# A change to a kernel

A Trainium2 kernel in raw Bass. Each change is traced through the code before it is run; then its result is given, and at the end why.

## The inputs

From the reference program:

~~~python
kernel_name = 'mk_flamingo_gated_d2_seqx_r8_33f818'
~~~

The reference program's inputs, by name, type and shape:

~~~text
x: float32 [64, 64, 128]
ctx_1024: float32 [64, 64, 128]
g_xattn: float32 [2]
g_ffn: float32 [2]
L0_xattn_Wg: float32 [128, 8]
L0_xattn_bg: float32 [8]
L0_xattn_W1: float32 [8, 128, 512]
L0_xattn_b1: float32 [8, 512]
L0_xattn_W2: float32 [8, 512, 128]
L0_xattn_b2: float32 [8, 128]
L0_ffn_gate_w: float32 [32, 128]
L0_ffn_gate_bias: float32 [32]
L0_ffn_w_gate: float32 [32, 64, 128]
L0_ffn_w_up: float32 [32, 64, 128]
L0_ffn_w_down: float32 [32, 128, 64]
L0_ffn_sh_gate: float32 [128, 128]
L0_ffn_sh_up: float32 [128, 128]
L0_ffn_sh_down: float32 [128, 128]
L1_xattn_W_Q: float32 [128, 128]
L1_xattn_b_Q: float32 [128]
L1_xattn_W_K: float32 [128, 128]
L1_xattn_b_K: float32 [128]
L1_xattn_W_V: float32 [128, 128]
L1_xattn_b_V: float32 [128]
L1_xattn_W_O: float32 [128, 128]
L1_xattn_b_O: float32 [128]
L1_ffn_W1: float32 [512, 128]
L1_ffn_b1: float32 [512]
L1_ffn_W2: float32 [128, 512]
L1_ffn_b2: float32 [128]
~~~

## The kernel

This version passes the check below. Parts that the changes do not touch are left out, as marked.

~~~python
from contextlib import ExitStack
import concourse.bass as bass
from concourse import mybir
F32 = mybir.dt.float32
F16 = mybir.dt.float16
I32 = mybir.dt.int32
U32 = mybir.dt.uint32
ALU = mybir.AluOpType
ACT = mybir.ActivationFunctionType
AX = mybir.AxisListType
P = 128
CT = 512
JT = CT // P
WSCALE = 64.0
EPS = 1e-5
SEQ = 64
HEADS, DK = 16, 8
ROUTED_SCALE = 2.5
ROWS = 256
TOP = 2
class Chain:
    def __init__(self, eng, sem):
        self.eng, self.sem, self.n = eng, sem, 0
    def __call__(self, ins):
        ins.then_inc(self.sem, 1)
        self.n += 1
        return ins
    def sync(self):
        self.eng.wait_ge(self.sem, self.n)
# ... lines 30 to 34 left out
def at_least(eng, sem, count):
    if isinstance(count, int) and count <= 0:
        return
    eng.wait_ge(sem, count)
class Norm:
    def __init__(self, name, sb, sem):
        self.stats = sb(name + "_stats", [P, JT, 6], F32)
# ... lines 42 to 52 stand in the diff
        self.lo_ready = sem(name + "_lo_ready")
def build_flamingo(nc, x_d, ctxT_d, g_xattn_d, g_ffn_d, wg_d, bg_d, w1_d, b1_d, w2_d, b2_d,
# ... lines 55 to 57 left out
    NT, NC = T // P, T // CT
    E8, FC = 8, 4
    E32, PAIRS = 32, 16
    NP = PAIRS + 1
    GROUPS, PER_GROUP, TOP_GROUPS = 8, 4, 4
    NTILE = T * TOP // ROWS + E8
# ... lines 64 to 69 stand in the diff
            return ctx.enter_context(nc.sbuf_tensor(name, shape, dt))
        def sem(name):
            return ctx.enter_context(nc.semaphore(name))
        x_sb = sb("x_sb", [P, NT, P], F32)
        w1 = sb("w1", [P, 2, E8 * FC * P], F16)
# ... lines 75 to 77 left out
        wdn = sb("wdn", [P, 2, NP * P], F16)
# ... lines 79 to 96 left out
        fb1_col = sb("fb1_col", [P, FC], F32)
        fb2_4 = sb("fb2_4", [P, JT, P], F32)
# ... lines 99 to 109 left out
        headmask = sb("headmask", [P, 4], F32)
# ... lines 111 to 130 left out
        nB, nC, nD = (Norm(n, sb, sem) for n in ("B", "C", "D"))
        cx = {}
        for s in ("C",):
            cx[s] = dict(f=sb(f"cx{s}_f", [P, CT], F32), hi=sb(f"cx{s}_hi", [P, CT], F16),
                         lo=sb(f"cx{s}_lo", [P, CT], F16), loaded=sem(f"cx{s}_loaded"),
                         hi_ready=sem(f"cx{s}_hi_ready"), lo_ready=sem(f"cx{s}_lo_ready"))
# ... lines 137 to 143 left out
        a_yg = stage[:, 1, 0:TOP * CT].rearrange("p (k j d) -> p k j d", k=TOP, d=P)
# ... lines 145 to 150 left out
        a_tw = sb("a_tw", [P, TOP, NT], F32)
# ... lines 152 to 163 left out
        a_gathered = sem("a_gathered")
# ... lines 165 to 184 left out
        a_r_ready = sem("a_r_ready")
        a_hh_ready = sem("a_hh_ready")
# ... lines 187 to 192 stand in the diff
        b_scb = sb("b_scb", [P, JT * GROUPS, 2, 2], F32)
        b_mx = sb("b_mx", [P, JT * GROUPS, 2], F32)
# ... lines 195 to 206 left out
        b_comb = sb("b_comb", [P, JT, E32], F32)
        b_cT = sb("b_cT", [2 * E32, CT], F16)
# ... lines 209 to 216 stand in the diff
        b_comb_ready = sem("b_comb_ready")
        b_combT_ready = sem("b_combT_ready")
        b_ch_ready = sem("b_ch_ready")
        b_cl_ready = sem("b_cl_ready")
# ... lines 221 to 223 left out
        b_u_used = sem("b_u_used")
        b_act_ready = sem("b_act_ready")
        b_ah_ready = sem("b_ah_ready")
        b_al_ready = sem("b_al_ready")
        b_down_done = sem("b_down_done")
        b_yT_ready = sem("b_yT_ready")
        b_y_ready = sem("b_y_ready")
        b_x_done = sem("b_x_done")
# ... lines 232 to 234 left out
        c_k = sb("c_k", [P, CT], F32)
        c_kh = sb("c_kh", [P, CT], F16)
        c_kl = sb("c_kl", [P, CT], F16)
        c_km = sb("c_km", [P, 2, 4, CT], F16)
# ... lines 239 to 252 left out
        c_k_ready = sem("c_k_ready")
        c_km_ready = sem("c_km_ready")
        c_vp_ready = sem("c_vp_ready")
        c_v_ready = sem("c_v_ready")
        c_s_ready = sem("c_s_ready")
        c_shift_ready = sem("c_shift_ready")
        c_exp_ready = sem("c_exp_ready")
        c_pT_ready = sem("c_pT_ready")
        c_pT_copied = sem("c_pT_copied")
# ... lines 262 to 267 left out
        c_y_used = sem("c_y_used")
        c_x_done = sem("c_x_done")
        d_g = w2[:, 0, :].bitcast(F32).rearrange("p (k t) -> p k t", k=FC)
        d_gh = w2[:, 1, 0:FC * CT].rearrange("p (k t) -> p k t", k=FC)
        d_gl = w2[:, 1, FC * CT:].rearrange("p (k t) -> p k t", k=FC)
# ... lines 273 to 281 stand in the diff
        ctx_half = (a_r[:, :, :, :].rearrange("p b k t -> p (b k t)"),
                    c_km[:, :, :, :].rearrange("p h r t -> p (h r t)").bitcast(F32))
# ... lines 284 to 303 left out
        ps4 = ctx.enter_context(nc.psum_tensor("ps4", [P, 4, 512], F32))
        ps2 = ctx.enter_context(nc.psum_tensor("ps2", [P, 2, 512], F32))
        ps_out = ctx.enter_context(nc.psum_tensor("ps_out", [P, 512], F32))
# ... lines 307 to 325 left out
        ] + [(gbias_bc[:, j, :], gate_bias_d.partition_broadcast(P)) for j in range(JT)] \
          + [(bv_bc[:, :], bv_d.partition_broadcast(P))] \
          + [(bo4[:, j, :], bo_d.partition_broadcast(P)) for j in range(JT)] \
          + [(fb2_4[:, j, :], fb2_d.partition_broadcast(P)) for j in range(JT)]
        N_CONST = 13
        GX0, GF0, GX1, GF1 = 0, 2, 1, 3
        def xt(c, j):
# ... lines 333 to 338 stand in the diff
        def upto(c):
            return max(0, min(c, NC)) if isinstance(c, int) else c
# ... lines 341 to 361 left out
        nB.used = (b_gu_ready, NP)
        nC.used, nD.used = (c_qp_ready, 1), (d_h_ready, FC)
# ... lines 364 to 369 left out
        def _(sp):
# ... lines 371 to 395 left out
            for half in range(2):
                sp.wait_ge(a_scattered[half], 16 * TOP * JT * NC // 2)
# ... lines 398 to 404 left out
            def load_ctx(s, c):
                at_least(sp, cx[s]["hi_ready"], c)
                at_least(sp, cx[s]["lo_ready"], c)
                sp.dma_start(cx[s]["f"][:, :], ctxT_d[:, bass.ds(c * CT, CT)]).then_inc(cx[s]["loaded"], 16)
            def store(c):
                sp.wait_ge(d_x_ready, c + 1)
                sp.dma_start(out_dram[:, bass.ds(c * JT, JT), :], x_out[:, :, :]).then_inc(stored, 16)
# ... lines 412 to 420 left out
        def _(pool):
            steps = [0]
            def step(ins):
                ins.then_inc(pool_step, 1)
# ... lines 425 to 452 left out
            pool.tensor_tensor(headmask[:, :], hm[:, 0, :], hm[:, 1, :], ALU.add).then_inc(const_ready, 1)
# ... lines 454 to 460 left out
            step(pool.memset(c_vbd[:, :, :, :, :], 0.0))
            pool.memset(c_vbd[0:SEQ, :, :, 0, DK:V9], 1.0).then_inc(const_ready, 1)
            pool.memset(c_vbd[SEQ:P, :, :, 1, DK:V9], 1.0).then_inc(const_ready, 1)
# ... lines 464 to 473 stand in the diff
            def take_indices(c, slot, idx, ready, count):
                indices.restart()
                at_least(pool, ready, count)
                indices(pool.tensor_copy(idx_now[:, slot, :, :], idx[:, :, bass.ds(c * JT, JT)]))
# ... lines 478 to 505 left out
            def gather(c, k, j):
                if (k, j) == (0, 0):
# ... lines 508 to 529 stand in the diff
            def split_hi(n):
# ... lines 531 to 538 left out
            for c in range(NC):
                act.wait_ge(a_xn_ready, c + 1)
                if c >= 2:
                    act.wait_ge(a_scattered[c % 2], 16 * TOP * JT * (c // 2))
                act.activation(a_hl16[:, c % 2, :, 0:P], a_xn[:, :, :], ACT.Copy).then_inc(a_xhi_ready, 1)
# ... lines 544 to 547 left out
            act.wait_ge(small_loaded, 16 * len(SMALL))
# ... lines 549 to 554 stand in the diff
                at_least(act, n.lo_ready, c)
                act.activation(n.hi[:, :], ps_misc[:, :], ACT.Copy).then_inc(n.hi_ready, 1)
            def ctx_hi(s, c):
# ... lines 558 to 560 left out
                act.activation(cx[s]["hi"][:, :], cx[s]["f"][:, :], ACT.Copy).then_inc(cx[s]["hi_ready"], 1)
            def copy_T(k, m):
                act.wait_ge(a_T_ready, k + 1)
                at_least(act, a_h_ready, 2 * (k - 1))
                act.activation(a_xT[:, m % 2, :, :], T16[m % 2], ACT.Copy).then_inc(a_xT_ready, 1)
            def relu(turn, k, m):
# ... lines 567 to 573 left out
                for f in range(FC):
                    if f % 2 == 0:
                        act.wait_ge(a_h_ready, k * 2 + (f // 2 + 1))
                    act.activation(a_r[:, m % 2, f, :], h_bank(m, f), ACT.Relu,
                                   bias=b1T[:, bass.ds(expert * FC + f, 1)], scale=1.0 / WSCALE)\
# ... lines 579 to 584 stand in the diff
                act.activation(b_th[:, :], ps_misc[:, 0:JT * E32], ACT.Tanh, scale=0.5 / WSCALE)\
                   .then_inc(b_score_ready, 1)
            def comb_hi(c):
                act.wait_ge(b_combT_ready, c + 1)
                at_least(act, b_gu_ready, NP * c)
# ... lines 590 to 592 left out
            def silu(c, e):
                act.wait_ge(b_g_ready, NP * c + e + 1)
                at_least(act, b_u_used, NP * c + max(e - 1, 0))
                act.activation(b_silu[:, e % 2, :], ps4[:, e % 2, :], ACT.Silu, scale=1.0 / WSCALE)\
# ... lines 597 to 604 stand in the diff
                act.activation(b_yT[:, :], ps_out[:, :], ACT.Copy).then_inc(b_yT_ready, 1)
            def query(c):
                act.wait_ge(c_qp_ready, c + 1)
                at_least(act, c_ql_ready, c)
                at_least(act, c_s_ready, BP * c)
                scale = DK ** -0.5 / WSCALE
# ... lines 611 to 613 left out
            def key(c):
# ... lines 615 to 617 left out
                act.activation(c_kh[:, :], ps_misc[:, :], ACT.Identity, bias=bk_col[:, 0:1],
                               scale=1.0 / WSCALE).then_inc(c_k_ready, 1)
            def exps(c, p):
                act.wait_ge(c_shift_ready, BP * c + p + 1)
                act.activation(c_p[:, p % 2, :], c_p[:, p % 2, :], ACT.Exp).then_inc(c_exp_ready, 1)
            def probs_copy(c, p):
                act.wait_ge(c_pT_ready, BP * c + p + 1)
                at_least(act, c_o_ready, BP * c + p - 1)
                act.activation(c_pT[:, p % 2, :, :], ps2[:, :, :].rearrange("p a (h t) -> p (a h) t", t=P),
                               ACT.Copy).then_inc(c_pT_copied, 1)
            def o_hi(c):
# ... lines 629 to 631 left out
                act.activation(c_oh[:, :], ps_misc[:, :], ACT.Copy).then_inc(c_oh_ready, 1)
# ... lines 633 to 640 stand in the diff
            def body(i):
                B, C, D = i, i - 1, i - 2
                for e in range(NP):
                    if has(B):
                        silu(B, e)
# ... lines 646 to 685 stand in the diff
            chain = Chain(dve, dve_chain)
            TT, TS, STT = dve.tensor_tensor, dve.tensor_scalar, dve.scalar_tensor_tensor
# ... lines 688 to 696 left out
            def ternary():
# ... lines 698 to 710 left out
                for k, w in enumerate((wt1, wt2)):
                    STT(out=w[:, :], in0=tern[:, k, :], scalar=tern_hs[:, k:k + 1], in1=tern_neg[:, k, :],
                        op0=ALU.is_gt, op1=ALU.subtract).then_inc(tern_ready, 1)
            def norm(n, c):
# ... lines 715 to 731 stand in the diff
                TT(n.lo[:, :], ps_misc[:, :], n.hi[:, :], ALU.subtract).then_inc(n.lo_ready, 1)
            def ctx_lo(s, c):
                dve.wait_ge(cx[s]["hi_ready"], c + 1)
                at_least(dve, cx[s]["used"][0], cx[s]["used"][1] * c)
                TT(cx[s]["lo"][:, :], cx[s]["f"][:, :], cx[s]["hi"][:, :], ALU.subtract)\
                    .then_inc(cx[s]["lo_ready"], 1)
# ... lines 738 to 751 left out
            def a_choose():
# ... lines 753 to 761 left out
                TT(a_m2, a_m16, a_m1, ALU.subtract).then_inc(a_chosen_ready, 1)
# ... lines 763 to 768 left out
            def a_weights():
                for k, m in enumerate((a_m1, a_m2)):
                    pick(a_v[:, k, :], a_logits, m)
                TT(a_e2[:, :], a_v[:, 1, :], a_v[:, 0, :], ALU.subtract).then_inc(a_shift_ready, 1)
# ... lines 773 to 825 left out
            def a_tables():
# ... lines 827 to 843 left out
                TS(tile_expert[:, :], a_tab[0:1, 0, :], float(E8 - 1), None, ALU.min).then_inc(a_table_ready, 1)
# ... lines 845 to 866 left out
            def hidden_split(k, m):
                dve.wait_ge(a_r_ready, k * FC + FC)
# ... lines 869 to 873 left out
            def result(turn, k, m, expert):
                dve.wait_ge(a_o_ready, k + 1)
                at_least(dve, a_y_stored[m % 2], turn * (16 * PER // 2) + 16 * (m // 2))
                STT(out=a_y[:, m % 2, :, :], in0=ps2[:, m % 2, 0:2 * P].rearrange("p (h d) -> p h d", d=P),
                    scalar=1.0 / WSCALE,
                    in1=b2_bc[:, bass.ds(expert * P, P)].unsqueeze(1).to_broadcast([P, 2, P]),
                    op0=ALU.mult, op1=ALU.add).then_inc(a_y_ready, 1)
            def tile(turn, k, m):
                if is_first(k):
                    hidden_split(0, 0)
# ... lines 884 to 902 stand in the diff
            a_norm_stats(0)
# ... lines 904 to 914 left out
            for odd, rows in ((0, slice(0, SEQ)), (1, slice(SEQ, P))):
                src = bv_bc[rows, :].rearrange("p (n o k) -> p n o k", o=2, k=DK)[:, :, odd, :]
                chain(dve.tensor_copy(bv8[rows, :].rearrange("p (b n k) -> p b n k", b=NB, k=DK),
                                      src.unsqueeze(1).to_broadcast([SEQ, NB, HEADS // 2, DK])))
            ternary()
# ... lines 920 to 927 stand in the diff
                dve.wait_ge(b_score_ready, c + 1)
                chain(TS(b_sc[:, :, :], b_th[:, :].rearrange("p (j e) -> p j e", e=E32), 0.5, 0.5,
                         ALU.mult, ALU.add))
                chain.sync()
                chain(TT(b_scb[:, :, :, :].rearrange("p (j g) a b -> p j (g a b)", j=JT), b_sc[:, :, :],
                         gbias_bc[:, :, :], ALU.add))
                chain.sync()
                a, b = b_scb[:, :, :, 0], b_scb[:, :, :, 1]
                chain(TT(b_mx[:, :, :], a, b, ALU.max))
                chain(TT(b_mn[:, :, :], a, b, ALU.min))
                chain.sync()
                chain(TT(b_t1[:, :], b_mx[:, :, 0], b_mx[:, :, 1], ALU.max))
                chain(TT(b_t2[:, :], b_mx[:, :, 0], b_mx[:, :, 1], ALU.min))
                chain(TT(b_t3[:, :], b_mn[:, :, 0], b_mn[:, :, 1], ALU.max))
                chain.sync()
                chain(TT(b_t2[:, :], b_t2[:, :], b_t3[:, :], ALU.max))
                chain.sync()
                chain(TT(b_gs[:, :, :].rearrange("p j g -> p (j g)"), b_t1[:, :], b_t2[:, :], ALU.add))
                chain.sync()
            def route_mask(c):
                rank8(b_gs[:, :, :])
                chain(TS(b_gm[:, :, :], rk[:, :, :], TOP_GROUPS - 0.5, None, ALU.is_lt))
                chain.sync()
                scb = b_scb[:, :, :, :].rearrange("p g a b -> p g (a b)")
                chain(TT(b_masked[:, :, :].rearrange("p j (g k) -> p (j g) k", k=PER_GROUP), scb,
                         b_gm[:, :, :].rearrange("p j g -> p (j g)").unsqueeze(2).to_broadcast([P, G4, PER_GROUP]),
                         ALU.mult))
                chain.sync()
# ... lines 956 to 974 left out
            def comb_lo(c):
                dve.wait_ge(b_ch_ready, c + 1)
                at_least(dve, b_gu_ready, NP * c)
                STT(out=b_cT[E32:2 * E32, :], in0=ps_misc[0:E32, :], scalar=ROUTED_SCALE, in1=b_cT[0:E32, :],
                    op0=ALU.mult, op1=ALU.subtract).then_inc(b_cl_ready, 1)
            def pair(c, e):
                n = NP * c + e
                dve.wait_ge(b_silu_ready, n + 1)
                dve.wait_ge(b_gu_ready, n + 1)
                TT(b_su[:, e % 2, :], ps4[:, 2 + e % 2, :], b_silu[:, e % 2, :], ALU.mult).then_inc(b_u_used, 1)
                dve.wait_ge(b_u_used, n + 1)
                at_least(dve, b_al_ready, NP * c + max(e - 1, 0))
                TT(b_act[:, e % 2, :], ps2[:, e % 2, :], b_su[:, e % 2, :], ALU.mult).then_inc(b_act_ready, 1)
            def b_update(c):
                dve.wait_ge(b_y_ready, c + 1)
                STT(out=xchunk(c), in0=ps_misc[:, :].rearrange("p (j d) -> p j d", d=P),
                    scalar=tgs[:, GF0:GF0 + 1], in1=xchunk(c), op0=ALU.mult, op1=ALU.add).then_inc(b_x_done, 1)
            def query_lo(c):
# ... lines 993 to 1008 stand in the diff
                for odd, rows in ((0, slice(0, SEQ)), (1, slice(SEQ, P))):
                    out = c_vbd[rows, :, :, odd, 0:DK].rearrange("p b n k -> p (b n) k")
                    last = STT(out=out, in0=ps_misc[rows, :].rearrange("p (n k) -> p n k", k=DK),
# ... lines 1012 to 1014 left out
            def shift(c, p):
                s = ps4[:, :, 0:4 * SEQ].rearrange("p q (r s) -> p q r s", s=SEQ)
                dve.wait_ge(c_s_ready, BP * c + p + 1)
                m = c_max[:, :].rearrange("p (q r) -> p q r", r=4)
                chain(dve.tensor_reduce(m, s, AX.X, ALU.max))
                chain.sync()
                at_least(dve, c_pT_ready, BP * c + p - 1)
                TT(c_p[:, p % 2, :].rearrange("p (q r s) -> p q r s", q=4, r=4), s,
                   m.unsqueeze(3).to_broadcast([P, 4, 4, SEQ]), ALU.subtract).then_inc(c_shift_ready, 1)
            def heads_norm(c, p):
                dve.wait_ge(c_o_ready, BP * c + p + 1)
                o = ps_out[:, 0:HEADS * V9].rearrange("p (h k) -> p h k", k=V9)
                chain(dve.reciprocal(c_rec[:, :].unsqueeze(2), o[:, :, DK:V9]))
                chain.sync()
                if p == 0:
                    at_least(dve, c_oT_ready, c)
                TT(c_on[:, p, :, :], o[:, :, 0:DK], c_rec[:, :].unsqueeze(2).to_broadcast([P, HEADS, DK]),
                   ALU.mult).then_inc(c_on_ready, 1)
            def o_lo(c):
                dve.wait_ge(c_oh_ready, c + 1)
                at_least(dve, c_y_ready, c)
                TT(c_ol[:, :], ps_misc[:, :], c_oh[:, :], ALU.subtract).then_inc(c_ol_ready, 1)
            def c_update(c):
                dve.wait_ge(c_y_ready, c + 1)
                STT(out=c_y[:, :, :], in0=ps_out[:, :].rearrange("p (j d) -> p j d", d=P), scalar=1.0 / WSCALE,
                    in1=bo4[:, :, :], op0=ALU.mult, op1=ALU.add).then_inc(c_y_used, 1)
# ... lines 1041 to 1060 stand in the diff
            route_groups(0)
            route_mask(0)
            route_top(0)
            comb_lo(0)
            def body(i):
# ... lines 1066 to 1131 stand in the diff
            def split_mm(out, w, x, start=True, stop=True):
                pe.matmul(out, w[0], x[0], start=start, stop=False)
                pe.matmul(out, w[0], x[1], start=False, stop=False)
                return pe.matmul(out, w[1], x[0], start=False, stop=stop)
            def wpart(w, k):
                return w[:, 0, k * P:(k + 1) * P], w[:, 1, k * P:(k + 1) * P]
# ... lines 1138 to 1146 left out
            def norm_T(n, c):
                misc_use(n.lo_ready, c + 1)
                pe.wait_ge(n.xn_ready, c + 1)
                transpose4(ps_misc, n.xn).then_inc(n.xT_ready, 1)
# ... lines 1151 to 1162 left out
            pe.matmul(ps2[:, 1, 0:NT * E8], ones16[:, 0:P], m16, start=True, stop=True).then_inc(a_counts_ready, 1)
# ... lines 1164 to 1213 left out
            def route(c):
                misc_use(b_score_ready, c + 1)
                pe.wait_ge(nB.hi_ready, c + 1)
                pe.wait_ge(nB.lo_ready, c + 1)
                for j in range(JT):
                    t = slice(j * P, (j + 1) * P)
                    out = ps_misc[:, j * E32:(j + 1) * E32]
                    g = wgate[:, 0, E8:E8 + E32], wgate[:, 1, E8:E8 + E32]
                    split_mm(out, (nB.hi[:, t], nB.lo[:, t]), g, stop=False)
                    last = pe.matmul(out, nB.lo[:, t], g[1], start=False, stop=True)
                last.then_inc(b_route_ready, 1)
# ... lines 1225 to 1228 left out
                    last = pe.transpose(ps_misc[0:E32, j * P:(j + 1) * P], b_comb[:, j, :], ident[:, :])
                last.then_inc(b_combT_ready, 1)
# ... lines 1231 to 1244 stand in the diff
                else:
                    last = pe.matmul(ps2[:, e % 2, :], unscale16[:, :], ones16[0:1, :], start=True, stop=True)
                last.then_inc(b_gu_ready, 1)
# ... lines 1248 to 1258 stand in the diff
                pe.wait_ge(b_yT_ready, c + 1)
                for j in range(JT):
# ... lines 1261 to 1263 left out
            def query(c):
                misc_use(c_q_ready, c + 1)
                pe.wait_ge(nC.hi_ready, c + 1)
                split_mm(ps_misc[:, :], wpart(watt, 0), (nC.hi[:, :], nC.lo[:, :])).then_inc(c_qp_ready, 1)
            def key(c):
                misc_use(c_k_ready, c + 1)
                pe.wait_ge(cx["C"]["hi_ready"], c + 1)
                pe.wait_ge(cx["C"]["lo_ready"], c + 1)
                split_mm(ps_misc[:, :], wpart(watt, 1), (cx["C"]["hi"][:, :], cx["C"]["lo"][:, :]))\
                    .then_inc(c_kp_ready, 1)
            def values(c):
                misc_use(c_v_ready, c + 1)
                for b in range(NB):
                    t = slice(b * SEQ, (b + 1) * SEQ)
                    for odd in range(2):
# ... lines 1279 to 1281 left out
                        last = split_mm(out, (cx["C"]["hi"][:, t], cx["C"]["lo"][:, t]), w)
                last.then_inc(c_vp_ready, 1)
            def scores(c, i, p):
                if p == 0:
# ... lines 1286 to 1292 stand in the diff
                    for q in range(4):
                        rows = slice(32 * q, 32 * q + 32)
                        out = ps4[half * SEQ:half * SEQ + SEQ, q, 0:4 * SEQ]
                        last = split_mm(out, (c_qh[rows, t], c_ql[rows, t]),
                                        (c_km[rows, 0, :, t], c_km[rows, 1, :, t]))
                last.then_inc(c_s_ready, 1)
            def probs_T(c, i, p):
                pe.wait_ge(c_exp_ready, BP * c + p + 1)
# ... lines 1301 to 1307 left out
            def weighted(c, i, p):
                pe.wait_ge(c_pT_copied, BP * c + p + 1)
# ... lines 1310 to 1316 stand in the diff
                        o = h * 2 * V9
                        last = pe.matmul(ps_out[half * SEQ:half * SEQ + SEQ, o:o + 2 * V9],
# ... lines 1319 to 1322 left out
            def o_T(c):
                misc_use(c_ol_ready, c + 1)
                pe.wait_ge(c_on_ready, BP * (c + 1))
# ... lines 1326 to 1329 left out
            def project(c):
                pe.wait_ge(c_oh_ready, c + 1)
                pe.wait_ge(c_ol_ready, c + 1)
                for j in range(JT):
# ... lines 1334 to 1358 stand in the diff
            comb_T(0)
            def body(i):
                B, C, D = i, i - 1, i - 2
                if not isinstance(i, int):
# ... lines 1363 to 1412 stand in the diff
                body(i)
            misc[:] = [(b_cl_ready, LOOP[1] + 1)]
# ... lines 1415 to 1457 left out
~~~

## The check

Each version is built for the chip and then run in the instruction-level simulator with its race detector on. The run must end, and the outputs must be finite and agree with the reference within bounds. A version can fail by a data race, a semaphore race, a deadlock, NaN or inf, wrong values, a read of memory that it has not written, or a refusal by the build. The simulator fills memory that was never written with NaN and refuses most reads of bytes that still belong to an earlier tile.

## Change 1, to the kernel above

~~~diff
--- before.py
+++ after.py
@@ -42,11 +42,14 @@
         self.mean_var = sb(name + "_mean_var", [P, JT, 2], F32)
         self.var_eps = sb(name + "_var_eps", [P, JT], F32)
         self.rstd = sb(name + "_rstd", [P, JT], F32)
+        self.neg_mean = sb(name + "_neg_mean", [P, JT], F32)
+        self.offset = sb(name + "_offset", [P, JT], F32)
         self.xn = sb(name + "_xn", [P, JT, P], F32)
         self.hi = sb(name + "_hi", [P, CT], F16)
         self.lo = sb(name + "_lo", [P, CT], F16)
         self.var_ready = sem(name + "_var_ready")
         self.rstd_ready = sem(name + "_rstd_ready")
+        self.offset_ready = sem(name + "_offset_ready")
         self.xn_ready = sem(name + "_xn_ready")
         self.xT_ready = sem(name + "_xT_ready")
         self.hi_ready = sem(name + "_hi_ready")
@@ -64,6 +67,7 @@
     XROWS = T * TOP + ROWS
     NB = CT // SEQ
     BP = NB // 2
+    LAG = 3
     V9 = DK + 1
     with ExitStack() as ctx:
         def sb(name, shape, dt):
@@ -187,6 +191,8 @@
         a_hl_ready = sem("a_hl_ready")
         a_o_ready = sem("a_o_ready")
         a_y_ready = sem("a_y_ready")
+        a_weighed = sem("a_weighed")
+        a_half_added = sem("a_half_added")
         a_x_done = sem("a_x_done")
         b_th = sb("b_th", [P, JT * E32], F32)
         b_sc = sb("b_sc", [P, JT, E32], F32)
@@ -209,8 +215,8 @@
         b_silu = sb("b_silu", [P, 2, CT], F32)
         b_su = sb("b_su", [P, 2, CT], F32)
         b_act = sb("b_act", [P, 2, CT], F32)
-        b_ah = sb("b_ah", [P, 3, CT], F16)
-        b_al = sb("b_al", [P, 3, CT], F16)
+        b_ah = sb("b_ah", [P, LAG + 1, CT], F16)
+        b_al = sb("b_al", [P, LAG + 1, CT], F16)
         b_yT = sb("b_yT", [P, CT], F32)
         b_route_ready = sem("b_route_ready")
         b_score_ready = sem("b_score_ready")
@@ -273,9 +279,10 @@
         d_y = a_r4[:, 2, :].rearrange("p (j d) -> p j d", d=P)
         x_out = a_r4[:, 3, :].rearrange("p (j d) -> p j d", d=P)
         d_h_ready = sem("d_h_ready")
-        d_g_ready = sem("d_g_ready")
+        d_gh_ready = sem("d_gh_ready")
         d_gl_ready = sem("d_gl_ready")
         d_y_ready = sem("d_y_ready")
+        d_y_used = sem("d_y_used")
         d_x_ready = sem("d_x_ready")
         stored = sem("stored")
         H = 2048
@@ -333,6 +340,7 @@
             return x_sb[:, bass.ds(c * JT + j, 1), :].rearrange("p a d -> p (a d)")
         def xchunk(c):
             return x_sb[:, bass.ds(c * JT, JT), :]
+        S_CTX, S_NORM_C, S_TC, S_Q, S_K, S_V, S_NORM_D, S_TD, S_WEIGH = 2, 0, 3, 6, 8, 12, 12, 15, 12
         LOOP = (3, NC - 1)
         def has(c):
             return not isinstance(c, int) or 0 <= c < NC
@@ -464,10 +472,13 @@
             def rstd(n, c):
                 pool.wait_ge(n.var_ready, c + 1)
                 pool.tensor_tensor(n.rstd[:, :], n.var_eps[:, :], half_pow[:, :], ALU.pow).then_inc(n.rstd_ready, 1)
+                pool.wait_ge(n.rstd_ready, c + 1)
+                pool.tensor_tensor(n.offset[:, :], n.neg_mean[:, :], n.rstd[:, :], ALU.mult)\
+                    .then_inc(n.offset_ready, 1)
             def low_part(c, e):
                 pool.wait_ge(b_ah_ready, NP * c + e + 1)
-                at_least(pool, b_down_done, NP * c + max(e - 2, 0))
-                pool.tensor_tensor(b_al[:, e % 3, :], b_act[:, e % 2, :], b_ah[:, e % 3, :],
+                at_least(pool, b_down_done, NP * c + max(e - LAG, 0))
+                pool.tensor_tensor(b_al[:, e % (LAG + 1), :], b_act[:, e % 2, :], b_ah[:, e % (LAG + 1), :],
                                    ALU.subtract).then_inc(b_al_ready, 1)
             pool.wait_ge(const_ready, N_CONST)
             indices = Chain(pool, a_idx_now_ready)
@@ -508,22 +519,29 @@
                     take_indices(c, 0, idx_y, a_x_done, c)
                 at = bass.IndirectOffsetOnAxis(ap=idx_now[:, 0, k, j:j + 1], axis=0)
                 pool.indirect_dma_start(a_yg[:, k, j, :], None, y_slots, at).then_inc(a_gathered, 16)
+            def gelu_lo(c, k):
+                pool.wait_ge(d_gh_ready, FC * c + k + 1)
+                at_least(pool, d_y_ready, c)
+                pool.tensor_tensor(d_gl[:, k, :], d_g[:, k, :], d_gh[:, k, :], ALU.subtract).then_inc(d_gl_ready, 1)
             for j in range(JT):
                 for k in range(TOP):
                     gather(0, k, j)
             rstd(nB, 0)
             def body(i):
                 for e in range(NP):
-                    if e == 0 and has(i - 1):
-                        rstd(nC, i - 1)
-                    if e < TOP * JT and has(i + 1):
-                        gather(i + 1, e % TOP, e // TOP)
-                    if e == 9 and has(i - 2):
-                        rstd(nD, i - 2)
-                    if e == 15 and has(i + 1):
-                        rstd(nB, i + 1)
                     if has(i):
                         low_part(i, e)
+                    if e == S_NORM_C and has(i - 1):
+                        rstd(nC, i - 1)
+                    if e == S_NORM_D and has(i - 2):
+                        rstd(nD, i - 2)
+                    if 2 <= e < 2 + TOP * JT and has(i + 1):
+                        gather(i + 1, (e - 2) % TOP, (e - 2) // TOP)
+                if has(i + 1):
+                    rstd(nB, i + 1)
+                if has(i - 2):
+                    for k in range(FC):
+                        gelu_lo(i - 2, k)
             run_pipeline(pool, body)
         @block.scalar
         def _(act):
@@ -549,6 +567,13 @@
             act.activation(tg[:, :], gates[:, :], ACT.Tanh).then_inc(tanh_ready, 1)
             act.activation(bqs_col[:, :], bq_col[:, :], ACT.Copy, scale=DK ** -0.5).then_inc(tanh_ready, 1)
             act.wait_ge(tanh_ready, 2)
+            def normalise(n, c):
+                act.wait_ge(n.offset_ready, c + 1)
+                at_least(act, n.xT_ready, c)
+                for j in range(JT):
+                    last = act.activation(n.xn[:, j, :], xt(c, j), ACT.Identity, bias=n.offset[:, j:j + 1],
+                                          scale=n.rstd[:, j:j + 1])
+                last.then_inc(n.xn_ready, 1)
             def norm_hi(n, c):
                 act.wait_ge(n.xT_ready, c + 1)
                 at_least(act, n.used[0], n.used[1] * c)
@@ -579,6 +604,12 @@
                        .then_inc(a_r_ready, 1)
             run_tiles(act, relu)
             act.wait_ge(a_o_ready, NTILE)
+            def weigh(c, k):
+                act.wait_ge(a_gathered, 16 * TOP * JT * (c + 1))
+                for j in range(JT):
+                    last = act.activation(a_yg[:, k, j, :], a_yg[:, k, j, :], ACT.Copy,
+                                          scale=a_tw[:, k, bass.ds(c * JT + j, 1)])
+                last.then_inc(a_weighed, 1)
             def score(c):
                 act.wait_ge(b_route_ready, c + 1)
                 at_least(act, b_comb_ready, c)
@@ -597,8 +628,8 @@
                    .then_inc(b_silu_ready, 1)
             def act_hi(c, e):
                 act.wait_ge(b_act_ready, NP * c + e + 1)
-                at_least(act, b_down_done, NP * c + max(e - 2, 0))
-                act.activation(b_ah[:, e % 3, :], b_act[:, e % 2, :], ACT.Copy).then_inc(b_ah_ready, 1)
+                at_least(act, b_down_done, NP * c + max(e - LAG, 0))
+                act.activation(b_ah[:, e % (LAG + 1), :], b_act[:, e % 2, :], ACT.Copy).then_inc(b_ah_ready, 1)
             def b_copy(c):
                 act.wait_ge(b_down_done, NP * (c + 1))
                 at_least(act, b_y_ready, c)
@@ -633,8 +664,13 @@
             def gelu(c, k):
                 act.wait_ge(d_h_ready, FC * c + k + 1)
                 at_least(act, d_gl_ready, FC * (c - 1) + k + 1)
-                act.activation(d_g[:, k, :], ps4[:, k, :], ACT.Gelu, bias=fb1_col[:, k:k + 1])\
-                   .then_inc(d_g_ready, 1)
+                at_least(act, d_y_ready, c)
+                act.activation(d_g[:, k, :], ps4[:, k, :], ACT.Gelu, bias=fb1_col[:, k:k + 1])
+                act.activation(d_gh[:, k, :], ps4[:, k, :], ACT.Gelu, bias=fb1_col[:, k:k + 1])\
+                   .then_inc(d_gh_ready, 1)
+            for k in range(TOP):
+                weigh(0, k)
+            normalise(nB, 0)
             norm_hi(nB, 0)
             score(0)
             comb_hi(0)
@@ -646,40 +682,51 @@
                         if e >= 1:
                             act_hi(B, e - 1)
                     if has(C):
-                        if e == 1:
+                        if e == S_CTX:
                             ctx_hi("C", C)
-                        if e == 4:
+                        if e == S_NORM_C + 1:
+                            normalise(nC, C)
+                        if e == S_TC:
                             norm_hi(nC, C)
-                        if e == 6:
+                        if e == S_Q:
                             query(C)
-                        if e == 8:
+                        if e == S_K:
                             key(C)
-                    if e == 14 and has(D):
-                        norm_hi(nD, D)
+                    if has(D):
+                        if e == S_NORM_D + 1:
+                            normalise(nD, D)
+                        if e == S_TD:
+                            norm_hi(nD, D)
+                    if has(B + 1) and e in (S_WEIGH, S_WEIGH + 2):
+                        weigh(B + 1, (e - S_WEIGH) // 2)
                 if has(B):
                     act_hi(B, NP - 1)
                     b_copy(B)
                 if has(C):
                     exps(C, 0)
                 if has(B + 1):
-                    norm_hi(nB, B + 1)
+                    normalise(nB, B + 1)
                 if has(C):
                     exps(C, 1)
                     probs_copy(C, 0)
                 if has(B + 1):
-                    score(B + 1)
+                    norm_hi(nB, B + 1)
                 if has(C):
                     exps(C, 2)
                     probs_copy(C, 1)
+                if has(B + 1):
+                    score(B + 1)
+                if has(C):
                     exps(C, 3)
                     probs_copy(C, 2)
                     probs_copy(C, 3)
+                if has(D):
+                    for k in range(FC):
+                        gelu(D, k)
+                if has(C):
                     o_hi(C)
                 if has(B + 1):
                     comb_hi(B + 1)
-                if has(D):
-                    for k in range(FC):
-                        gelu(D, k)
             run_pipeline(act, body)
         @block.vector
         def _(dve):
@@ -715,17 +762,13 @@
                 for j in range(JT):
                     chain(dve.bn_stats(n.stats[:, j, :], xt(c, j)))
                 chain.sync()
+                at_least(dve, n.xn_ready, c)
                 for j in range(JT):
                     chain(dve.bn_aggr(n.mean_var[:, j, :], n.stats[:, j, :]))
                 chain.sync()
+                TS(n.neg_mean[:, :].unsqueeze(2), n.mean_var[:, :, 0:1], -1.0, None, ALU.mult)
                 TS(n.var_eps[:, :].unsqueeze(2), n.mean_var[:, :, 1:2], EPS, None, ALU.add)\
                     .then_inc(n.var_ready, 1)
-                dve.wait_ge(n.rstd_ready, c + 1)
-                at_least(dve, n.xT_ready, c)
-                for j in range(JT):
-                    last = TS(n.xn[:, j, :], xt(c, j), n.mean_var[:, j, 0:1], n.rstd[:, j:j + 1],
-                              ALU.subtract, ALU.mult)
-                last.then_inc(n.xn_ready, 1)
             def norm_lo(n, c):
                 dve.wait_ge(n.hi_ready, c + 1)
                 at_least(dve, n.used[0], n.used[1] * c)
@@ -884,19 +927,13 @@
                 if tile_exists(k + 1):
                     hidden_split(k + 1, m + 1)
                 result(turn, k, m, dve.value_load(tile_expert[0:1, bass.ds(k, 1)], min_val=0, max_val=E8 - 1))
-            def combine(c, k):
-                if k == 0:
-                    dve.wait_ge(a_gathered, 16 * TOP * JT * (c + 1))
-                for j in range(JT):
-                    t = c * JT + j
-                    ins = STT(out=xt(c, j), in0=a_yg[:, k, j, :],
-                              scalar=a_tw[:, k, bass.ds(t, 1)], in1=xt(c, j), op0=ALU.mult, op1=ALU.add)
-                    if k == 0:
-                        chain(ins)
-                if k == 0:
-                    chain.sync()
-                else:
-                    ins.then_inc(a_x_done, 1)
+            def combine(c):
+                for k in range(TOP):
+                    dve.wait_ge(a_weighed, TOP * c + (k + 1))
+                    if k == 1:
+                        dve.wait_ge(a_half_added, c + 1)
+                    STT(out=xchunk(c), in0=a_yg[:, k, :, :], scalar=1.0, in1=xchunk(c), op0=ALU.mult,
+                        op1=ALU.add).then_inc((a_half_added, a_x_done)[k], 1)
             dve.wait_ge(const_ready, N_CONST)
             a_choose()
             a_places()
@@ -920,8 +957,6 @@
             dve.wait_ge(tern_ready, 2)
             chain.restart()
             run_tiles(dve, tile)
-            combine(0, 0)
-            combine(0, 1)
             G4 = JT * GROUPS
             G4 = JT * GROUPS
             def route_groups(c):
@@ -993,16 +1028,21 @@
                 dve.wait_ge(c_q_ready, c + 1)
                 at_least(dve, c_s_ready, BP * c)
                 TT(c_ql[:, :], c_q[:, :], c_qh[:, :], ALU.subtract).then_inc(c_ql_ready, 1)
-            def key_masks(c):
-                dve.wait_ge(c_k_ready, c + 1)
-                at_least(dve, c_s_ready, BP * c)
-                chain(TT(c_kl[:, :], c_k[:, :], c_kh[:, :], ALU.subtract))
-                for r in range(4):
-                    chain(TS(c_km[:, 0, r, :], c_kh[:, :], headmask[:, r:r + 1], None, ALU.mult))
-                chain.sync()
-                for r in range(4):
-                    last = TS(c_km[:, 1, r, :], c_kl[:, :], headmask[:, r:r + 1], None, ALU.mult)
-                last.then_inc(c_km_ready, 1)
+            def key_masks(c, step):
+                if step == 0:
+                    dve.wait_ge(c_k_ready, c + 1)
+                    at_least(dve, c_s_ready, BP * c)
+                    chain(TT(c_kl[:, :], c_k[:, :], c_kh[:, :], ALU.subtract))
+                    for r in range(2):
+                        chain(TS(c_km[:, 0, r, :], c_kh[:, :], headmask[:, r:r + 1], None, ALU.mult))
+                if step == 1:
+                    for r in range(2, 4):
+                        chain(TS(c_km[:, 0, r, :], c_kh[:, :], headmask[:, r:r + 1], None, ALU.mult))
+                    chain.sync()
+                if step == 2:
+                    for r in range(4):
+                        last = TS(c_km[:, 1, r, :], c_kl[:, :], headmask[:, r:r + 1], None, ALU.mult)
+                    last.then_inc(c_km_ready, 1)
             def values(c):
                 dve.wait_ge(c_vp_ready, c + 1)
                 at_least(dve, c_o_ready, BP * c)
@@ -1041,20 +1081,15 @@
                 dve.wait_ge(c_y_used, c + 1)
                 STT(out=xchunk(c), in0=c_y[:, :, :], scalar=tg[:, GX1:GX1 + 1], in1=xchunk(c), op0=ALU.mult,
                     op1=ALU.add).then_inc(c_x_done, 1)
-            def gelu_split(c, k):
-                dve.wait_ge(d_g_ready, FC * c + k + 1)
-                if k == 0:
-                    at_least(dve, d_y_ready, c)
-                chain(dve.tensor_copy(d_gh[:, k, :], d_g[:, k, :]))
-                chain.sync()
-                TT(d_gl[:, k, :], d_g[:, k, :], d_gh[:, k, :], ALU.subtract).then_inc(d_gl_ready, 1)
             def d_update(c):
                 dve.wait_ge(d_y_ready, c + 1)
-                chain(TT(d_y[:, :, :], ps_out[:, :].rearrange("p (j d) -> p j d", d=P), fb2_4[:, :, :], ALU.add))
-                chain.sync()
+                TT(d_y[:, :, :], ps2[:, 0, :].rearrange("p (j d) -> p j d", d=P), fb2_4[:, :, :], ALU.add)\
+                    .then_inc(d_y_used, 1)
+                dve.wait_ge(d_y_used, c + 1)
                 at_least(dve, stored, 16 * c)
                 STT(out=x_out[:, :, :], in0=d_y[:, :, :], scalar=tg[:, GF1:GF1 + 1], in1=xchunk(c), op0=ALU.mult,
                     op1=ALU.add).then_inc(d_x_ready, 1)
+            combine(0)
             dve.wait_ge(a_x_done, 1)
             norm(nB, 0)
             norm_lo(nB, 0)
@@ -1066,66 +1101,66 @@
                 B, C, D = i, i - 1, i - 2
                 chain.restart()
                 for e in range(NP):
+                    if e == S_NORM_C and has(C):
+                        dve.wait_ge(b_x_done, C + 1)
+                    if e == S_NORM_D and has(D):
+                        dve.wait_ge(c_x_done, D + 1)
+                    if has(B):
+                        pair(B, e)
                     if has(C):
-                        if e == 0:
-                            dve.wait_ge(b_x_done, C + 1)
+                        if e == S_NORM_C:
                             norm(nC, C)
-                        if e == 2:
+                        if e == S_CTX:
                             ctx_lo("C", C)
-                        if e == 4:
+                        if e == S_TC:
                             norm_lo(nC, C)
-                        if e == 6:
+                        if e == S_Q:
                             query_lo(C)
-                        if e == 8:
-                            key_masks(C)
-                        if e == 11:
+                        if S_K <= e < S_K + 3:
+                            key_masks(C, e - S_K)
+                        if e == S_V:
                             values(C)
                     if has(D):
-                        if e == 9:
-                            dve.wait_ge(c_x_done, D + 1)
+                        if e == S_NORM_D:
                             norm(nD, D)
-                        if e == 14:
+                        if e == S_TD:
                             norm_lo(nD, D)
-                    if e in (13, 14) and has(B + 1):
-                        combine(B + 1, e - 13)
-                        if e == 14:
-                            dve.wait_ge(a_x_done, B + 2)
-                    if e == 15 and has(B + 1):
-                        norm(nB, B + 1)
-                    if has(B):
-                        pair(B, e)
+                if has(B + 1):
+                    combine(B + 1)
+                    dve.wait_ge(a_x_done, B + 2)
+                if has(C):
+                    shift(C, 0)
                 if has(B):
                     b_update(B)
-                if has(C):
-                    shift(C, 0)
+                if has(B + 1):
+                    norm(nB, B + 1)
+                if has(C):
+                    shift(C, 1)
                 if has(B + 1):
                     norm_lo(nB, B + 1)
-                if has(C):
-                    shift(C, 1)
-                if has(B + 1):
-                    route_groups(B + 1)
                 if has(C):
                     shift(C, 2)
                     heads_norm(C, 0)
                 if has(B + 1):
-                    route_mask(B + 1)
+                    route_groups(B + 1)
                 if has(C):
                     shift(C, 3)
                     heads_norm(C, 1)
                 if has(B + 1):
+                    route_mask(B + 1)
+                if has(C):
+                    heads_norm(C, 2)
+                if has(B + 1):
                     route_top(B + 1)
                 if has(C):
-                    heads_norm(C, 2)
                     heads_norm(C, 3)
                     o_lo(C)
+                if has(D):
+                    d_update(D)
+                if has(C):
+                    c_update(C)
                 if has(B + 1):
                     comb_lo(B + 1)
-                if has(C):
-                    c_update(C)
-                if has(D):
-                    for k in range(FC):
-                        gelu_split(D, k)
-                    d_update(D)
             run_pipeline(dve, body)
         @block.tensor
         def _(pe):
@@ -1231,14 +1266,16 @@
             def gate_up(c, e):
                 x = (nB.hi[:, :], nB.lo[:, :])
                 if e == 0:
-                    pe.wait_ge(b_cl_ready, c + 1)
                     at_least(pe, c_shift_ready, BP * upto(c - 1))
-                    at_least(pe, d_g_ready, FC * upto(c - 2))
+                    at_least(pe, d_gh_ready, FC * upto(c - 2))
                     at_least(pe, c_pT_copied, BP * upto(c - 1))
                 at_least(pe, b_u_used, NP * c + max(e - 1, 0))
                 split_mm(ps4[:, e % 2, :], wpart(wgu_g, e), x).then_inc(b_g_ready, 1)
                 split_mm(ps4[:, 2 + e % 2, :], wpart(wgu_u, e), x)
                 at_least(pe, b_act_ready, NP * c + max(e - 1, 0))
+                if e == 0:
+                    pe.wait_ge(b_cl_ready, c + 1)
+                    at_least(pe, d_y_used, upto(c - 2))
                 if e < PAIRS:
                     w = sel[:, e, :, :].rearrange("p a b -> p (a b)")
                     last = pe.matmul(ps2[:, e % 2, :], w, b_cT[:, :], start=True, stop=True)
@@ -1248,11 +1285,10 @@
             def down(c, e):
                 if e == 0:
                     at_least(pe, c_y_used, upto(c - 1))
-                    at_least(pe, d_x_ready, upto(c - 2))
                     at_least(pe, b_yT_ready, upto(c))
                 pe.wait_ge(b_ah_ready, NP * c + e + 1)
                 pe.wait_ge(b_al_ready, NP * c + e + 1)
-                split_mm(ps_out[:, :], wpart(wdn, e), (b_ah[:, e % 3, :], b_al[:, e % 3, :]),
+                split_mm(ps_out[:, :], wpart(wdn, e), (b_ah[:, e % (LAG + 1), :], b_al[:, e % (LAG + 1), :]),
                          start=(e == 0), stop=(e == NP - 1)).then_inc(b_down_done, 1)
             def b_out_T(c):
                 misc_use(b_x_done, c + 1)
@@ -1286,7 +1322,7 @@
                     for s in (c_q_ready, c_ql_ready, c_km_ready):
                         pe.wait_ge(s, c + 1)
                     at_least(pe, b_u_used, NP * upto(i + 1))
-                    at_least(pe, d_g_ready, FC * upto(i - 2))
+                    at_least(pe, d_gh_ready, FC * upto(i - 2))
                 at_least(pe, c_shift_ready, BP * c + p)
                 for half in range(2):
                     t = slice((2 * p + half) * SEQ, (2 * p + half + 1) * SEQ)
@@ -1310,7 +1346,6 @@
                 if p == 0:
                     pe.wait_ge(c_v_ready, c + 1)
                     at_least(pe, b_yT_ready, upto(i + 1))
-                    at_least(pe, d_x_ready, upto(i - 2))
                 at_least(pe, c_on_ready, BP * c + p)
                 for half in range(2):
                     for h in range(HEADS // 2):
@@ -1334,25 +1369,28 @@
                     t = slice(j * P, (j + 1) * P)
                     last = split_mm(ps_out[:, t], (c_oh[:, t], c_ol[:, t]), wpart(watt, 3))
                 last.then_inc(c_y_ready, 1)
-            def d_hidden(c, i):
-                pe.wait_ge(nD.hi_ready, c + 1)
-                pe.wait_ge(nD.lo_ready, c + 1)
-                at_least(pe, c_shift_ready, BP * upto(i))
-                at_least(pe, d_g_ready, FC * c)
-                for k in range(FC):
+            def d_hidden(c, i, part):
+                if part == 0:
+                    pe.wait_ge(nD.hi_ready, c + 1)
+                    pe.wait_ge(nD.lo_ready, c + 1)
+                    at_least(pe, c_shift_ready, BP * upto(i))
+                    at_least(pe, b_u_used, NP * upto(i + 1))
+                    at_least(pe, d_gh_ready, FC * c)
+                for k in (2 * part, 2 * part + 1):
                     w = wt1[:, k * P:(k + 1) * P]
                     pe.matmul(ps4[:, k, :], w, nD.hi[:, :], start=True, stop=False)
                     pe.matmul(ps4[:, k, :], w, nD.lo[:, :], start=False, stop=True).then_inc(d_h_ready, 1)
             def d_out(c, i):
                 pe.wait_ge(d_gl_ready, FC * (c + 1))
-                at_least(pe, c_y_used, upto(i))
-                at_least(pe, d_x_ready, c)
+                at_least(pe, c_pT_copied, BP * upto(i))
+                at_least(pe, b_act_ready, NP * upto(i + 1))
+                at_least(pe, d_y_used, c)
                 for j in range(JT):
                     t = slice(j * P, (j + 1) * P)
                     for k in range(FC):
                         w = wt2[:, k * P:(k + 1) * P]
-                        pe.matmul(ps_out[:, t], d_gh[:, k, t], w, start=(k == 0), stop=False)
-                        last = pe.matmul(ps_out[:, t], d_gl[:, k, t], w, start=False, stop=(k == FC - 1))
+                        pe.matmul(ps2[:, 0, t], d_gh[:, k, t], w, start=(k == 0), stop=False)
+                        last = pe.matmul(ps2[:, 0, t], d_gl[:, k, t], w, start=False, stop=(k == FC - 1))
                 last.then_inc(d_y_ready, 1)
             norm_T(nB, 0)
             route(0)
@@ -1363,50 +1401,59 @@
                     misc[:] = [(b_cl_ready, i + 1)]
                 for e in range(NP):
                     if has(C):
-                        if e == 3:
+                        if e == S_TC:
                             norm_T(nC, C)
-                        if e == 5:
+                        if e == S_Q:
                             query(C)
-                        if e == 7:
+                        if e == S_K:
                             key(C)
-                        if e == 9:
+                        if e == S_V:
                             values(C)
-                    if e == 13 and has(D):
+                    if e == S_TD and has(D):
                         norm_T(nD, D)
                     if has(B):
                         gate_up(B, e)
-                        if e >= 2:
-                            down(B, e - 2)
+                        if e >= LAG:
+                            down(B, e - LAG)
                 if has(B):
-                    down(B, NP - 2)
+                    for e in range(NP - LAG, NP - 1):
+                        down(B, e)
+                if has(C):
+                    scores(C, i, 0)
+                if has(B):
                     down(B, NP - 1)
                     b_out_T(B)
-                if has(C):
-                    scores(C, i, 0)
-                if has(B + 1):
-                    norm_T(nB, B + 1)
                 if has(C):
                     scores(C, i, 1)
                     probs_T(C, i, 0)
                 if has(B + 1):
-                    route(B + 1)
+                    norm_T(nB, B + 1)
                 if has(C):
                     scores(C, i, 2)
                     probs_T(C, i, 1)
                     weighted(C, i, 0)
+                if has(B + 1):
+                    route(B + 1)
+                if has(C):
                     scores(C, i, 3)
                     probs_T(C, i, 2)
                     weighted(C, i, 1)
                     probs_T(C, i, 3)
+                if has(D):
+                    d_hidden(D, i, 0)
+                if has(C):
                     weighted(C, i, 2)
+                if has(D):
+                    d_hidden(D, i, 1)
+                if has(C):
                     weighted(C, i, 3)
                     o_T(C)
+                if has(D):
+                    d_out(D, i)
+                if has(C):
                     project(C)
                 if has(B + 1):
                     comb_T(B + 1)
-                if has(D):
-                    d_hidden(D, i)
-                    d_out(D, i)
             for i in range(LOOP[0]):
                 body(i)
             with pe.Fori(*LOOP) as i:
~~~

### Trace

1. The hunks, in order.
   - Norm gains `neg_mean`, `offset`, `offset_ready`.
   - `LAG = 3`; `b_ah`/`b_al` go from 3 slots to 4.
   - New `a_weighed`, `a_half_added`, `d_y_used`; `d_g_ready` becomes `d_gh_ready`; `S_*` step constants.
   - Pool: `rstd` also writes `offset`; gathers move to e = 2..9; new `gelu_lo`.
   - ACT: `normalise` (writes `xn`), `weigh` (scales `a_yg` in place), a second Gelu into `d_gh`, a new tail order.
   - DVE: `norm` loses the `xn` writes; `combine` takes whole chunks; `key_masks` in three steps; `gelu_split` gone; `d_update` reads `ps2[:, 0]`; `pair` runs first at each step.
   - PE: `b_cl_ready` wait moves inside `gate_up`; `d_x_ready` waits leave `down` and `weighted`; `d_hidden` in two parts; `d_out` writes ps2 bank 0.

2. Norm data. `neg_mean` is written by a `TS` without an increment; the next `TS` carries `var_ready`. Can Pool read `neg_mean` early? The Trainium skill states that the VectorE queue is strict FIFO and that a held-back next op starts after the pipe empties; the increment on the later op of the same queue covers the earlier one. Pool then waits `rstd_ready` c+1 on itself before reading `n.rstd`, which the GPSIMD core rule asks for. ACT waits `offset_ready` c+1, which follows `rstd`. Backward: DVE waits `n.xn_ready` c before rewriting, so `neg_mean`, `var_eps`, `rstd` and `offset` of chunk c-1 have all been consumed. Closed both ways.

3. `normalise` reads `xt(c, j)` on ACT, and the residual writers are on DVE. `b_update(c)` waits `b_y_ready`, which descends from the experts, `nB.hi`, `xT_ready` and so `xn_ready`. `c_update(c)` descends from `nC` the same way. The forward edge is x write, `bn_stats`, `var_ready`, Pool, ACT. `xn` itself is guarded by `n.xT_ready` c.

4. `weigh`. ACT waits `a_gathered` 16·8·(c+1). Could gathers of chunk c+1 fill the count? `gather(c, 0, 0)` calls `take_indices(..., a_x_done, c)`, so none is issued until `combine(c-1)` has finished, itself after both weighs. With c=0 there are 128 increments, c=1 256: exact. `combine` waits `TOP*c + 1`, then `+2` and `a_half_added` c+1 before rereading x. In-place `a_yg` elements are read and written by one instruction. `a_tw` was completed by the routing prologue; the expert results that feed the gathers come after it in DVE order. The operand is `Copy` with a `[P, 1]` scale; the Trainium skill allows per-partition scale pointers.

5. `b_ah` slots. Slot e % 4 was last read by `down(e-4)`; the wait is `NP*c + max(e-3, 0)`, so e=4 needs down 0, e=16 needs 13 downs (0..12). For e=0..3 the wait is `NP*c`, all earlier chunks. PE runs `down(e-3)` after `gate_up(e)`, so down 0 comes at trip 3, before act_hi(4) at trip 5. The tail runs down 14, 15, then 16; trip 16 ran 13. All 17 are present.

6. Loop deadlock, middle iteration. e=0: `pair(B,0)`, then `norm(nC)`. Pool `low_part(0)` needs `act_hi(B,0)`, at ACT trip 1 after `silu(1)`, which needs only `gate_up(1)`. Then `rstd(nC)`, ACT `normalise` at trip 1, PE `norm_T(nC)` at 3. ACT `norm_hi` and DVE `norm_lo` follow at 3; PE query at 6 waits `nC.lo_ready`. Query, key at 8 and values at 12 each precede the `gate_up` of that trip, and consumers come after `silu` or `pair` of that trip. `norm(nD)` at 12, `normalise` at 13, `norm_T` at 15 after `c_v_ready`. Weigh at 12 needs gathers issued by Pool trip 9. No cycle.

7. Tail deadlock. `scores 0` needs `b_u_used` of all pairs, which does not need down 16. Then shift 0; down 16, `b_out_T`; `b_update`, `norm(nB)`; Pool `rstd`; ACT `exps 0`, `normalise`; PE scores 1, probs_T 0, `norm_T(nB)`. DVE shift 1 needs scores 1, which sits before `norm_T`. `norm_hi` follows exps 1 and probs_copy 0. Shift 2 needs scores 2; route then score then `route_groups` all run forward. `weighted 1` needs `heads_norm 0`, which precedes `route_groups`. ACT gelus come before `o_hi`; both `d_hidden` parts lie before `o_T` on PE, so they do not wait on `o_hi`. `d_out` needs Pool `gelu_lo`, then `d_update`, then project, `c_update`, `comb_T`. Pool's rstd precedes `gelu_lo`. No wait points backward.

8. ps4. `d_hidden` waits `c_shift_ready` BP·upto(i), which covers chunk i-1, and all `b_u_used`. The next `gate_up` and `scores` wait `d_gh_ready`, carried by the second Gelu, so both reads of a bank are finished.

9. ps2 bank 0. `d_out` waits `c_pT_copied` for all of C, `b_act_ready` for all of B, and `d_y_used` c. The next `gate_up(·,0)` waits `d_y_used` upto(c-2) before its ps2 matmul. What of i = NC, where no `gate_up` runs and `probs_T` writes ps2? `probs_T` waits `c_exp_ready`, which needs `shift` on DVE, queued behind the previous `d_update`. That read is ordered even there.

10. ps_out with the removed waits: `d_out` no longer writes it. `down` keeps `c_y_used`. `weighted` at i = NC follows `c_update` through the same shift chain.

11. Moved `b_cl_ready` wait: the ps4 matmuls read `nB.hi/lo`, for which `route` waited earlier on PE; `b_cT` is read only after the wait. ps_misc order still ends at `comb_T`, matching `misc[:] = [(b_cl_ready, i + 1)]`.

12. `d_gh`, `d_gl`: gelu waits `d_y_ready` c, and `d_g` waits `d_gl_ready` of the previous chunk. `gelu_lo` reads SBUF only, legal for GpSimd. Its subtraction uses the Gelu rounded to F16, equal in effect to the old copy. `d_y` is reread after `d_y_used`. `key_masks` writes `c_kl` and syncs at step 1 before step 2 reads it.

13. Space grows by 2 KiB plus small norm columns per partition; the total cannot be formed from the printed lines. The riskiest new access is `d_out` into ps2 bank 0, closed by `c_pT_copied`, `b_act_ready` and `d_y_used`. No fault followed from any step, so the forecast is a pass, with the dynamic scale operand and the left-out lines as remaining doubt.

Verdict before the run: it passes the check (chance of passing: 82 in 100).

### Result

The version passed the check.

## Why change 1 passed

A near version deadlocked:

~~~text
DeadlockException: Deadlock detected!
simulate(): machine quiescent with 31 timeline(s) still parked — deadlock:
  core 0 I-2020: parked on SemWait { wait: SyncWait { sync_type: semaphore, id: 125, ant_name: Some("C_offset_ready"), wait_mode: sem_ge_imm, wait_value: Some(1), wait_reg: None }, receive_overhead_ns: 8 }
  core 0 I-336: parked on SemWait { wait: SyncWait { sync_type: semaphore, id: 138, ant_name: Some("cxC_hi_ready"), wait_mode: sem_ge_reg, wait_value: None, wait_reg: Some("SP_SP___fori_330_i_snap_333") }, receive_overhead_ns: 0 }
[cut]
~~~

From that version to this one:

~~~diff
--- before.py
+++ after.py
@@ -341,5 +341,5 @@
         def xchunk(c):
             return x_sb[:, bass.ds(c * JT, JT), :]
-        S_CTX, S_NORM_C, S_TC, S_Q, S_K, S_V, S_NORM_D, S_TD, S_WEIGH = 0, 1, 3, 6, 8, 12, 13, 15, 12
+        S_CTX, S_NORM_C, S_TC, S_Q, S_K, S_V, S_NORM_D, S_TD, S_WEIGH = 2, 0, 3, 6, 8, 12, 12, 15, 12
         LOOP = (3, NC - 1)
         def has(c):
@@ -685,5 +685,5 @@
                         if e == S_CTX:
                             ctx_hi("C", C)
-                        if e == S_NORM_C:
+                        if e == S_NORM_C + 1:
                             normalise(nC, C)
                         if e == S_TC:
@@ -694,5 +694,5 @@
                             key(C)
                     if has(D):
-                        if e == S_NORM_D:
+                        if e == S_NORM_D + 1:
                             normalise(nD, D)
                         if e == S_TD:
~~~

The easiest place to break was the new three-engine loop around `offset_ready`. In each trip ACT queues `act_hi(B, e - 1)` before the C and D work, while Pool runs `rstd(nC, i - 1)` only after `low_part(i, e)`, which waits for `act_hi` of the same e. With `S_NORM_C` 0, Pool needs `act_hi(B, 0)`, queued in ACT trip 1. The line `if e == S_NORM_C + 1:` puts `normalise(nC, C)` in that trip, after it. For D, `S_NORM_D` 12 needs `act_hi` 12, queued in trip 13, where `if e == S_NORM_D + 1:` stands.

The near version had `S_NORM_C` 1 and `if e == S_NORM_C:`. ACT trip 1 then waited in `normalise` for the offset, Pool sat in `low_part` 1 before `rstd`, and `act_hi` 1 lay in ACT trip 2, behind that wait. The message names this: `C_offset_ready`, `wait_value: Some(1)`, chunk 0 of C. The SP wait on `cxC_hi_ready` is likely a consequence. D had the same cycle at 13, not run. The rule comes from the code: each block issues in its written order, so an engine must not wait for something that needs its own later instruction.

The trace in hindsight. Step 6 decided it: it names `low_part(0)`, `act_hi(B,0)` at ACT trip 1 and `normalise` in that trip, the real protection. It gives trips 12 and 13 for D without tracing `low_part` 12. One clause there is false: silu(1) "needs only gate_up(1)". `silu` also waits `b_u_used`, here for NP*c, a count `gate_up` already waits for, so the order stands. Step 2 is wrong that the GPSIMD core rule asks for Pool's wait on `rstd_ready`: that rule concerns partitions which a different core wrote, while `rstd` and `offset` both start at partition 0, so each core rereads its own. Step 4 on `a_tw` and step 9 on `probs_T` writing ps2 rested partly on left-out lines. The pass settles the space and scale-operand doubts for the build and simulator; it settles nothing for the chip.

To carry over. When a normalisation is moved to another engine inside a software pipeline, check for each step that everything the producing engine queues before its signal can finish without an instruction the waiting engine queues after its wait.
